# A change to a kernel

A Trainium2 kernel in raw Bass. Each change is traced through the code before it is run; then its result is given, and at the end why.

## The inputs

The reference program's inputs, by name, type and shape:

~~~text
x: float32 [256, 512]
src: int32 [8192]
dst: int32 [8192]
edge_attr_512: float32 [8192, 512]
node_vec1: float32 [256, 1]
L0_gnn_gcn_W: float32 [7, 512, 512]
L0_gnn_gcn_b: float32 [7, 512]
L0_gnn_norm_g: float32 [7, 512]
L0_gnn_norm_b: float32 [7, 512]
L0_gnn_vn_emb: float32 [512]
L0_gnn_vn_W1: float32 [6, 512, 512]
L0_gnn_vn_b1: float32 [6, 512]
L0_gnn_vn_g: float32 [6, 512]
L0_gnn_vn_beta: float32 [6, 512]
L0_gnn_vn_W2: float32 [6, 512, 512]
L0_gnn_vn_b2: float32 [6, 512]
L1_gnn_f_w1: float32 [64, 16]
L1_gnn_f_b1: float32 [16]
L1_gnn_f_w2: float32 [16, 16]
L1_gnn_f_b2: float32 [16]
L1_gnn_s1_w: float32 [4, 16, 512]
L1_gnn_s1_b: float32 [4, 512]
L1_gnn_b1_w: float32 [4, 16, 512]
L1_gnn_b1_b: float32 [4, 512]
L1_gnn_wq: float32 [4, 512, 512]
L1_gnn_bq: float32 [4, 512]
L1_gnn_wk: float32 [4, 512, 512]
L1_gnn_bk: float32 [4, 512]
L1_gnn_wv: float32 [4, 512, 512]
L1_gnn_bv: float32 [4, 512]
L1_gnn_wo: float32 [4, 512, 512]
L1_gnn_bo: float32 [4, 512]
L1_gnn_s2_w: float32 [4, 16, 512]
L1_gnn_s2_b: float32 [4, 512]
L1_gnn_b2_w: float32 [4, 16, 512]
L1_gnn_b2_b: float32 [4, 512]
L1_gnn_m_w1: float32 [4, 512, 512]
L1_gnn_m_b1: float32 [4, 512]
L1_gnn_m_w2: float32 [4, 512, 512]
L1_gnn_m_b2: float32 [4, 512]
L2_gnn_wc: float32 [512, 512]
L2_gnn_wn: float32 [512, 512]
L2_gnn_bias: float32 [512]
L3_gnn_path_coeffs: float32 [64]
L3_gnn_path_indices: int32 [64, 3]
~~~

## The kernel

This version passes the check below. Parts that the changes do not touch are left out, as marked.

~~~python
from contextlib import ExitStack
import concourse.bass as bass
import concourse.mybir as mybir
import numpy as np
F32 = mybir.dt.float32
BF16 = mybir.dt.bfloat16
I32 = mybir.dt.int32
ALU = mybir.AluOpType
ACT = mybir.ActivationFunctionType
AX = mybir.AxisListType
P = 128
N = 256
NT = N // P
D = 512
CT = D // P
# ... lines 16 to 19 left out
HEADS = 4
DH = D // HEADS
NF = 32
NC = 16
SEGS, EXT, PATHS = 16, 32, 64
SIZES = [10, 14, 14, 14, 12]
GROUPS = len(SIZES)
TG = max(SIZES)
# ... lines 28 to 43 stand in the diff
BY_ACT = 3
# ... lines 45 to 50 stand in the diff
DEN_SCALE = float(2.0 ** 40)
DEN_SHIFT = float(40 * np.log(2.0))
DEN_TINY = float(2.0 ** -60)
TWO_PI = 2 * np.pi
PI_A = 6.28125
PI_B = float(np.floor((TWO_PI - PI_A) * 2 ** 24) / 2 ** 24)
PI_C = float(TWO_PI - PI_A - PI_B)
# ... lines 58 to 61 left out
def column_table():
    at, col = {}, 0
    for name, n in COL_A + COL_B:
        at[name] = col
        col += CT * n
    return at, CT * sum(n for _, n in COL_A), CT * sum(n for _, n in COL_B)
# ... lines 68 to 71 left out
class Steps:
    def __init__(self, eng, sem):
        self.eng, self.sem, self.base, self.n = eng, sem, 0, 0
    def link(self, ins):
        self.mark(ins)
        self.await_marked()
    def mark(self, ins):
        self.n += 1
        ins.then_inc(self.sem, 1)
    def await_marked(self):
        self.eng.wait_ge(self.sem, self.base + self.n)
    def enter(self, it, per):
        self.outer, self.start, self.per = self.base, self.base + self.n, per
        self.base, self.n = it * per + self.start, 0
    def leave(self, times):
        assert self.n == self.per, self.n
        self.base, self.n = self.start, self.per * times
def gnn_stack_kernel(nc, A, out):
    COL, NCOL_A, NCOL_B = column_table()
    ctx = ExitStack()
    with ctx:
        def sb(name, shape, dt=F32):
            return ctx.enter_context(nc.sbuf_tensor(name, shape, dt))
        def sem(name):
            return ctx.enter_context(nc.semaphore(name))
        PS = ctx.enter_context(nc.psum_tensor("PS", [P, 8, 512], F32))
        def chunks(bank):
            return PS[:, bank:bank + 2, :].rearrange("p b (c n) -> p (b c) n", n=N)
        GW = TG * D
        big = sb("big", [P, 5 * GW])
        part = [big[:, i * GW:(i + 1) * GW].rearrange("p (j d) -> p j d", j=TG) for i in range(5)]
# ... lines 103 to 105 left out
        R = big[:, 3 * GW:3 * GW + 10 * 1024]
        spare = big[:, 3 * GW + 10 * 1024:5 * GW]
# ... lines 108 to 113 left out
        x = sb("x", [P, NT, D])
        h = sb("h", [P, NT, D])
        xn = sb("xn", [P, NT, D])
# ... lines 117 to 133 left out
        tail = sb("tail", [P, 8 * D])
        brow = tail[:, 0:4 * D]
        tabw = tail[:, 4 * D:6 * D].rearrange("q (i d) -> q i d", i=2)
        prod = tail[:, 0:RING * TG * EXT].rearrange("p (r j u) -> p r j u", r=RING, u=EXT)
        assert RING * TG * EXT <= 4 * D
        assert RING * TG * EXT + TG * P <= 8 * D
        prods = [tail[:, RING * TG * EXT:RING * TG * EXT + TG * P].rearrange("p (j q) -> p j q", q=P), sb("prods1", [P, TG, P])]
        hotd_xn = xn[:, :, :].rearrange("p t (i n) -> p (t i) n", n=N)
# ... lines 142 to 154 stand in the diff
        dst_f = sb("dst_f", [P, ET])
        dst_n = sb("dst_n", [P, ET])
        iota_f = sb("iota_f", [P, N])
        iota_b = sb("iota_b", [P, N], BF16)
        iota_p = sb("iota_p", [P, NT])
# ... lines 160 to 166 left out
        ident = sb("ident", [P, P])
# ... lines 168 to 173 left out
        zero, ln_tiny, den_shift, one, ln_eps = (consts[:, i:i + 1] for i in range(5))
# ... lines 175 to 212 left out
        path = sb("path", [1, (PATHS + AHEAD) * 4], I32)
        path_raw = sb("path_raw", [1, PATHS * 3], I32)
        coef = sb("coef", [P, PATHS])
        x_in, edges_in, par_in, gb_in = map(sem, ["x_in", "edges_in", "par_in", "gb_in"])
        noise_in, path_in, path_clear = map(sem, ["noise_in", "path_in", "path_clear"])
        w_in = [sem(f"w_in{i}") for i in range(6)]
        tabw_in = [sem(f"tabw_in{i}") for i in range(2)]
        x2_in = [sem(f"x2_in{g}") for g in range(GROUPS)]
        x1_in = [sem(f"x1_in{g}") for g in range(GROUPS)]
        h_kept = sem("h_kept")
        out_done = sem("out_done")
        zeroed, consts_set, edges_f, hot_ready, src_squared, src_hot, hot_used, cnt_set, cntT_done, cntT_set = map(
            sem, ["zeroed", "consts_set", "edges_f", "hot_ready", "src_squared", "src_hot", "hot_used", "cnt_set",
                  "cntT_done", "cntT_set"])
        par_turned, cols_set = map(sem, ["par_turned", "cols_set"])
        angle_set, emb_set, cond_a, cond_z, cond_e, cond_s, cond_b, cond_set = map(
            sem, ["angle_set", "emb_set", "cond_a", "cond_z", "cond_e", "cond_s", "cond_b", "cond_set"])
        st_set, ln_var, ln_est, ln_out, tr_done, yT_done = map(
            sem, ["st_set", "ln_var", "ln_est", "ln_out", "tr_done", "yT_done"])
        bias_added = sem("bias_added")
        dve_step, act_step, pool_step = sem("dve_step"), sem("act_step"), sem("pool_step")
        b1_in, hT_ready, vn_hidden, vn_var, vn_est, vn_act, vn_half, vn_set = map(
            sem, ["b1_in", "hT_ready", "vn_hidden", "vn_var", "vn_est", "vn_act", "vn_half", "vn_set"])
        indeg_done, md_ready, mdT_done, ex_ready, mex_ready, den_done, num_done, rec_est, z_ready, conv_done = map(
            sem, ["indeg_done", "md_ready", "mdT_done", "ex_ready", "mex_ready", "den_done", "num_done",
                  "rec_est", "z_ready", "conv_done"])
        tab_done, tab_ready, y_ready, yT_ready, q_done, k_done, v_done, q_ready, k_ready, v_ready = map(
            sem, ["tab_done", "tab_ready", "y_ready", "yT_ready", "q_done", "k_done", "v_done", "q_ready", "k_ready",
                  "v_ready"])
        sc_done, smax_ready, exp_ready, p_ready, pT_done, pT_act, pT_dve, o_done, o_ready, proj_done = map(
            sem, ["sc_done", "smax_ready", "exp_ready", "p_ready", "pT_done", "pT_act", "pT_dve", "o_done", "o_ready",
                  "proj_done"])
        up_done, up_ready, down_done = map(sem, ["up_done", "up_ready", "down_done"])
# ... lines 246 to 259 stand in the diff
        def rows(ap):
            return ap.rearrange("(c p) n -> p c n", p=P)
        def one_row(ap):
            return ap.rearrange("(a n) -> a n", a=1)
        def nodes(ap):
            return ap.rearrange("(t p) d -> p t d", p=P)
        @block.sync
        def _(sp):
            def load_w(i, weight, bias):
                sp.dma_start(wbuf[i], rows(weight)).then_inc(w_in[i], 16)
                if bias is not None:
                    sp.dma_start(bias_of(i), spread(one_row(bias))).then_inc(w_in[i], 16)
            def spread(row):
                return row.to_broadcast([P, D])
            def load_tab(i, b):
                ws, bs, wb, bb = [("s1_w", "s1_b", "b1_w", "b1_b"), ("s2_w", "s2_b", "b2_w", "b2_b")][i]
                for g in range(4):
                    weight, bias = ((ws, bs), (wb, bb))[g // 2]
                    sp.dma_start(tabw[32 * g:32 * g + NC, i, :], A["L1_gnn_" + weight][b, :, :]).then_inc(tabw_in[i], 16)
                    sp.dma_start(tabw[32 * g + NC:32 * g + NC + 1, i, :],
                                 A["L1_gnn_" + bias][bass.ds(b, 1), :]).then_inc(tabw_in[i], 16)
            sp.dma_start(src_i[:], A["src"].rearrange("(p t) -> p t", t=ET)).then_inc(edges_in, 16)
            sp.dma_start(dst_i[:], A["dst"].rearrange("(p t) -> p t", t=ET)).then_inc(edges_in, 16)
            sp.dma_start(emb, A["node_vec1"].rearrange("n a -> a n").to_broadcast([2 * NF, N])).then_inc(noise_in, 16)
            sp.dma_start(fw1[:], A["L1_gnn_f_w1"]).then_inc(noise_in, 16)
            sp.dma_start(fw2[:], A["L1_gnn_f_w2"]).then_inc(noise_in, 16)
            sp.dma_start(fb[:, 0:1], A["L1_gnn_f_b1"].rearrange("(n a) -> n a", a=1)).then_inc(noise_in, 16)
            sp.dma_start(fb[:, 1:2], A["L1_gnn_f_b2"].rearrange("(n a) -> n a", a=1)).then_inc(noise_in, 16)
            sp.dma_start(x[:], nodes(A["x"])).then_inc(x_in, 16)
            for tile, names in ((par_a, COL_A), (par_b, COL_B)):
                r = 0
                for name, n in names:
                    full = ("L1_gnn_" if name in ("bq", "bk", "m_b1") else "L0_gnn_") + name
                    a = A[full]
# ... lines 294 to 296 left out
            sp.dma_start(path_raw[:], A["L3_gnn_path_indices"].rearrange("(a k) c -> a (k c)", a=1)).then_inc(path_in, 16)
            sp.dma_start(coef[:], one_row(A["L3_gnn_path_coeffs"]).to_broadcast([P, PATHS])).then_inc(path_in, 16)
            load_w(0, A["L0_gnn_gcn_W"][0], A["L0_gnn_gcn_b"][0])
            load_w(1, A["L0_gnn_vn_W1"][0], None)
            load_w(2, A["L0_gnn_vn_W2"][0], None)
            sp.dma_start(b1_rows, A["L0_gnn_vn_b1"].rearrange("(a l) d -> a (l d)", a=1)).then_inc(b1_in, 16)
            for k, name in enumerate(("norm_g", "norm_b")):
                sp.dma_start(gb[:, k, :], A["L0_gnn_" + name][LAYERS - 1:LAYERS, :].to_broadcast([P, D])).then_inc(gb_in, 16)
            load_w(5, A["L1_gnn_wv"][0], A["L1_gnn_bv"][0])
            load_w(3, A["L1_gnn_wq"][0], None)
            load_w(4, A["L1_gnn_wk"][0], None)
            load_tab(0, 0)
            load_tab(1, 0)
            def edge_group(g):
# ... lines 311 to 318 stand in the diff
                sp.dma_start(wbuf[0], rows(A["L0_gnn_gcn_W"][bass.ds(l, 1)].rearrange("a k n -> (a k) n"))).then_inc(w_in[0], 16)
                sp.dma_start(bias_of(0), spread(A["L0_gnn_gcn_b"][bass.ds(l, 1), :])).then_inc(w_in[0], 16)
            with sp.Fori(1, LAYERS - 1) as l:
                conv_weights(l)
                sp.wait_ge(vn_hidden, l)
                sp.dma_start(wbuf[1], rows(A["L0_gnn_vn_W1"][bass.ds(l, 1)].rearrange("a k n -> (a k) n"))).then_inc(w_in[1], 16)
                sp.wait_ge(vn_half, l * 2)
                sp.dma_start(wbuf[2], rows(A["L0_gnn_vn_W2"][bass.ds(l, 1)].rearrange("a k n -> (a k) n"))).then_inc(w_in[2], 16)
            conv_weights(LAYERS - 1)
            sp.wait_ge(vn_hidden, LAYERS - 1)
            load_w(1, A["L1_gnn_m_w1"][0], None)
            sp.wait_ge(vn_half, (LAYERS - 1) * 2)
            load_w(2, A["L1_gnn_m_w2"][0], A["L1_gnn_m_b2"][0])
            sp.wait_ge(conv_done, 2 * LAYERS)
            sp.wait_ge(bias_added, LAYERS)
            load_w(0, A["L1_gnn_wo"][0], A["L1_gnn_bo"][0])
            def w_at(name, b):
                return rows(A["L1_gnn_" + name][bass.ds(b, 1)].rearrange("a k n -> (a k) n"))
            with sp.Fori(0, BLOCKS - 1) as b:
# ... lines 338 to 346 left out
                sp.dma_start(bias_of(5), spread(A["L1_gnn_bv"][bass.ds(b + 1, 1), :])).then_inc(w_in[5], 16)
# ... lines 348 to 352 left out
                sp.dma_start(bias_of(0), spread(A["L1_gnn_bo"][bass.ds(b + 1, 1), :])).then_inc(w_in[0], 16)
# ... lines 354 to 358 left out
                sp.dma_start(bias_of(2), spread(A["L1_gnn_m_b2"][bass.ds(b + 1, 1), :])).then_inc(w_in[2], 16)
            sp.wait_ge(q_done, 2 * BLOCKS)
            load_w(3, A["L2_gnn_wn"], None)
            sp.wait_ge(v_done, 2 * BLOCKS)
            sp.wait_ge(v_ready, 2 * BLOCKS)
            load_w(5, A["L2_gnn_wc"], A["L2_gnn_bias"])
            for t in range(NT):
                sp.wait_ge(h_ready, t + 1)
                sp.dma_start(nodes(h_rows)[:, t, :], h[:, t, :]).then_inc(h_kept, 16)
# ... lines 368 to 374 stand in the diff
            sp.wait_ge(final, 2)
            sp.dma_start(nodes(out)[:, 1, :], x[:, 1, :]).then_inc(out_done, 16)
            sp.wait_ge(out_done, 32)
        @block.gpsimd
        def _(pool):
            pool.memset(ident[:], 0.0).then_inc(zeroed, 1)
            pool.memset(ones[:], 1.0).then_inc(consts_set, 1)
            pool.memset(consts[:, 0:1], 0.0).then_inc(consts_set, 1)
            pool.memset(consts[:, 1:2], DEN_TINY).then_inc(consts_set, 1)
            pool.memset(consts[:, 2:3], DEN_SHIFT).then_inc(consts_set, 1)
            pool.memset(one, 1.0).then_inc(consts_set, 1)
            pool.memset(minus_half[:], -0.5).then_inc(consts_set, 1)
            pool.memset(ln_eps, LN_EPS).then_inc(consts_set, 1)
            pool.memset(condT[:], 1.0).then_inc(consts_set, 1)
            pool.iota(iota_f[:], pattern=[[1, N]], base=0, channel_multiplier=0,
                      allow_small_or_imprecise_dtypes=True).then_inc(consts_set, 1)
            pool.iota(iota_b[:], pattern=[[1, N]], base=0, channel_multiplier=0,
# ... lines 392 to 406 stand in the diff
                pool.memset(freq[half, 2:3], float(np.pi / 2) * k).then_inc(consts_set, 1)
            pool.wait_ge(zeroed, 1)
            pool.wait_ge(consts_set, CONSTS - 1)
            pool.affine_select(out=ident[:], in_=ident[:], compare_op=ALU.not_equal, fill=1.0, base=0,
                               pattern=[[-1, P]], channel_multiplier=1).then_inc(consts_set, 1)
            steps = Steps(pool, pool_step)
            link = steps.link
            pool.wait_ge(consts_set, CONSTS)
            pool.wait_ge(noise_in, 16 * 5)
            link(pool.tensor_scalar(freq[:, 0:1], freq_i[:], float(np.float32(TWO_PI / 16)), None, ALU.mult))
            link(pool.tensor_scalar(emb, emb, freq[:, 0:1], None, ALU.mult))
            link(pool.tensor_scalar(turns, emb, float(1 / TWO_PI), freq[:, 1:2], ALU.mult, ALU.add))
            link(pool.tensor_scalar(turns, turns, ROUND, None, ALU.add))
            link(pool.tensor_scalar(turns, turns, -ROUND, None, ALU.add))
            for third in (PI_A, PI_B, PI_C):
                link(pool.tensor_scalar(turn_part, turns, third, None, ALU.mult))
                link(pool.tensor_tensor(emb, emb, turn_part, ALU.subtract))
            link(pool.tensor_scalar(turns, emb, freq[:, 2:3], PI_CLIP, ALU.add, ALU.min))
# ... lines 425 to 439 left out
            def zero_sums(g):
                pool.memset(part[SUM_AT[g]][:, ZERO_CUT[1]:SIZES[g], :], 0.0).then_inc(acc_zero, 1)
            def fetch_sources(g):
                for j in range(SIZES[g]):
                    tile = START[g] + j
                    pool.indirect_dma_start(out=part[SOURCE_AT[g]][:, j, :], out_offset=None, in_=h_rows,
                                            in_offset=bass.IndirectOffsetOnAxis(ap=src_i[:, tile:tile + 1], axis=0)
# ... lines 447 to 449 left out
            zero_sums(0)
            inverse_root(LN_L3)
            pool.wait_ge(edges_in, 32)
            pool.wait_ge(h_kept, 16 * NT)
# ... lines 454 to 460 stand in the diff
                    fetch_sources(g + 1)
        @block.scalar
        def _(act):
            steps = Steps(act, act_step)
            def turned(tr):
# ... lines 466 to 468 left out
            def hot_turn(i, first):
                for k in range(HOT - BY_ACT, HOT):
                    if not first:
                        act.wait_ge(hot_used, i * HOT + (k + 1 - HOT))
                    act.activation(hot_s[:, k, :], iota_f[:], ACT.Square,
                                   bias=src_n[:, bass.ds(i * HOT + k, 1)]).then_inc(src_squared, 1)
                for k in range(HOT - BY_ACT, HOT):
                    n = k + 1 - (HOT - BY_ACT)
                    act.wait_ge(src_squared, i * BY_ACT + n)
                    act.activation(hot_s[:, k, :], hot_s[:, k, :], ACT.Relu, bias=one, scale=-1.0).then_inc(src_hot, 1)
            act.preload_act_table_set("natural_log_exp_and_others")
            act.wait_ge(consts_set, CONSTS)
# ... lines 481 to 485 left out
            act.activation(emb, turns, ACT.Sin, bias=zero[0:2 * NF, :]).then_inc(emb_set, 1)
            act.preload_act_table_set("natural_log_exp_and_others")
            act.wait_ge(cond_z, 1)
            act.activation(ce, cz, ACT.Exp, bias=zero[0:NC, :], scale=-1.0).then_inc(cond_e, 1)
            def layer0(l, first):
                for b in turned(l):
                    for c in (2 * b, 2 * b + 1):
                        if first:
                            act.activation(hT[:, c, :], chunks(0)[:, c, :], ACT.Relu, bias=zero).then_inc(hT_ready, 1)
                        else:
                            act.activation(hT[:, c, :], chunks(0)[:, c, :], ACT.Relu,
                                           bias=cols[:, bass.ds(l * CT + (COL["norm_b"] - CT + c), 1)],
                                           scale=cols[:, bass.ds(l * CT + (COL["norm_g"] - CT + c), 1)],
                                           accum_out=hsum[:, c:c + 1]).then_inc(hT_ready, 1)
                for b in range(2):
                    act.wait_ge(mdT_done, l * 2 + (b + 1))
                    act.activation(ex[:, :, b * N:(b + 1) * N], halves(6 + b), ACT.Exp, bias=zero).then_inc(ex_ready, 1)
                for b in range(2):
                    act.wait_ge(den_done, l * 2 + (b + 1))
                    steps.link(act.activation(rec[:, 2 * b:2 * b + 2, :], chunks(0)[:, 2 * b:2 * b + 2, :], ACT.Ln,
                                              bias=ln_tiny, scale=DEN_SCALE))
                    act.activation(rec[:, 2 * b:2 * b + 2, :], rec[:, 2 * b:2 * b + 2, :], ACT.Exp, bias=den_shift,
                                   scale=-1.0).then_inc(rec_est, 1)
# ... lines 509 to 511 left out
            for g in range(4):
                act.activation(condT[32 * g:32 * g + NC, :], PS[0:NC, 7, 0:N], ACT.Identity, bias=fb[:, 1:2]).then_inc(cond_set, 1)
# ... lines 514 to 517 left out
            def table(k, t):
                for part in range(2):
                    act.wait_ge(tab_done, k * 4 + (2 * t + part + 1))
                    act.activation(tab[:, part, t, :], PS[:, 4 + 2 * part + t, :], ACT.Identity,
                                   bias=zero if part else one).then_inc(tab_ready, 1)
            def y_turned(k, bank):
                for t in range(NT):
                    act.wait_ge(yT_done, k * 2 + (t + 1))
                    for i in range(1 + t):
                        some = slice(2 * i, 2 * i + 2) if t else slice(0, CT)
# ... lines 528 to 530 left out
            def block1(b, last):
                y_turned(b * 2, 2)
                for hd in range(HEADS):
                    act.wait_ge(q_done, b * 2 + (hd // 2 + 1))
                    act.activation(qT[:, hd, :], chunks(0)[:, hd, :], ACT.Identity,
                                   bias=cols[:, bass.ds(b * CT + (COL["bq"] + hd), 1)]).then_inc(q_ready, 1)
                for t in range(NT):
                    act.wait_ge(smax_ready, b * 2 + (t + 1))
                    for hd in range(HEADS):
                        k = t * HEADS + hd
                        act.activation(prob[:, t, hd, :], prob[:, t, hd, :], ACT.Exp,
                                       bias=nmax[:, k:k + 1]).then_inc(exp_ready, 1)
                for i in range(2):
                    act.wait_ge(pT_done, b * 4 + (2 * i + 1))
                    act.activation(probT[:, 0, 2 * i:2 * i + 2, :], chunks(4)[:, 2 * i:2 * i + 2, :],
                                   ACT.Copy).then_inc(pT_act, 1)
                for i in range(2):
                    act.wait_ge(o_done, b * 2 + (i + 1))
                    act.activation(oT[:, 2 * i:2 * i + 2, :], chunks(0)[:, 2 * i:2 * i + 2, :], ACT.Copy).then_inc(o_ready, 1)
# ... lines 550 to 552 left out
                for c in range(CT):
                    act.wait_ge(up_done, b * 2 + (c // 2 + 1))
                    act.activation(mT[:, c, :], chunks(2)[:, c, :], ACT.Relu,
                                   bias=cols[:, bass.ds(b * CT + (COL["m_b1"] + c), 1)]).then_inc(up_ready, 1)
                if not last:
# ... lines 558 to 564 left out
            for t in range(NT):
                act.wait_ge(tr_done, TR_L2 * 2 + (t + 1))
                act.activation(hT[:, :, t * P:(t + 1) * P], turned_tile(t), ACT.Relu, bias=zero).then_inc(yT_ready, 1)
            for t in range(NT):
                act.wait_ge(beta_done, t + 1)
                act.activation(v[:, t, :], PS[:, 2 + t, :], ACT.Copy).then_inc(beta_ready, 1)
            def hot(g, j):
                tile = START[g] + j
                act.activation(hotd(j), iota_f[:], ACT.Square, bias=dst_n[:, tile:tile + 1]).then_inc(hot_squared, 1)
                act.wait_ge(hot_squared, tile + 1)
                act.activation(hotd(j), hotd(j), ACT.Relu, bias=one, scale=-1.0).then_inc(hotd_ready, 1)
# ... lines 576 to 605 stand in the diff
                return pe.matmul(o, lhsT, rhs, start=start, stop=stop)
            with pe.Fori(0, ET // HOT) as i:
                for k in range(HOT):
                    pe.wait_ge(hot_ready, i * (2 * HOT - BY_ACT) + (k + 1 + min(k + 1, HOT - BY_ACT)))
                    if k >= HOT - BY_ACT:
                        pe.wait_ge(src_hot, i * BY_ACT + (k + 1 - (HOT - BY_ACT)))
                    for s in range(NT):
                        ins = pe.matmul(PS[:, 2 + s, 0:N], hot_s[:, k, s * P:(s + 1) * P], hot_d[:, k, :],
                                        start=False, stop=True, skip_group_check=True)
                    ins.then_inc(hot_used, 1)
            pe.wait_ge(consts_set, CONSTS)
            pe.wait_ge(par_in, 16 * (len(COL_A) + len(COL_B)))
            pe.transpose(PS[:, 0, 0:NCOL_A], par_a, ident[0:NCOL_A, 0:NCOL_A]).then_inc(par_turned, 1)
            pe.transpose(PS[:, 1, 0:NCOL_B], par_b, ident[0:NCOL_B, 0:NCOL_B]).then_inc(par_turned, 1)
# ... lines 620 to 626 left out
            def turn(tr, ready, value):
                for t in range(NT):
                    pe.wait_ge(ready, value + (t + 1))
                    for c in range(CT):
                        ins = pe.transpose(chunks(0)[:, c, t * P:(t + 1) * P], xn[:, t, c * P:(c + 1) * P], ident[:])
                        if t == NT - 1 and c % 2:
                            ins.then_inc(tr_done, 1)
            def dense(bank, inT, i, done, ready, value):
                for t in range(NT):
                    for c in range(CT):
                        if t == 0 and c % 2 == 0 and ready is not None:
# ... lines 638 to 786 left out
            def turn_tile(t):
                pe.wait_ge(ln_out, OUT_L2 * 2 + (t + 1))
                for c in range(CT):
                    ins = pe.transpose(turned_tile(t)[:, c, :], xn[:, t, c * P:(c + 1) * P], ident[:])
# ... lines 791 to 807 left out
                for t in range(NT):
                    ins = mm(PS[:, 6 + s, :], cntT[:, t, s * P:(s + 1) * P], v[:, t, :], t == 0, t == NT - 1)
                ins.then_inc(gamma_done, 1)
            def add_tile(g, j):
                for t in range(NT):
# ... lines 813 to 846 stand in the diff
            link = steps.link
            carried = []
            def carry():
                carried.append(0)
                dve.memset(idle[0:1, len(carried):len(carried) + 1], 0.0)
            def stats(t, inp):
                return dve.bn_stats(st[:, t, :], inp[:, t, :])
            def aggregate(n, t):
# ... lines 855 to 857 left out
                dve.tensor_scalar(var[:, t:t + 1], mv[:, t, 1:2], LN_EPS, None, ALU.add).then_inc(ln_var, 1)
# ... lines 859 to 866 left out
            def normalise(n, t, inp):
                dve.wait_ge(ln_est, n * 2 + (t + 1))
                dve.tensor_scalar(xn[:, t, :], inp[:, t, :], mv[:, t, 0:1], rstd[:, t:t + 1],
                                  ALU.subtract, ALU.mult).then_inc(ln_out, 1)
            def residual(t, bank, done, value, to):
                dve.wait_ge(done, value + (t + 1))
                link(dve.tensor_tensor(to[:, t, :], PS[:, bank + t, :], to[:, t, :], ALU.add))
                stats(t, to).then_inc(st_set, 1)
            def add_bias(i, to):
                for t in range(NT):
                    ins = dve.tensor_tensor(to[:, t, :], to[:, t, :], bias_of(i), ALU.add)
                ins.then_inc(bias_added, 1)
            dve.memset(path[:], 0).then_inc(path_clear, 1)
# ... lines 880 to 882 left out
            dve.tensor_scalar(dst_n[:], dst_i[:], -1.0, None, ALU.mult).then_inc(edges_f, 1)
            dve.tensor_scalar(src_n[:], src_i[:], -1.0, None, ALU.mult).then_inc(edges_f, 1)
            dve.memset(PS[:, 2:4, :], 0.0).then_inc(edges_f, 1)
            dve.wait_ge(edges_f, 5)
            dve.wait_ge(consts_set, CONSTS)
            def hot(tile, k):
                if k < HOT - BY_ACT:
                    dve.tensor_scalar(hot_s[:, k, :], iota_b[:], src_f[:, bass.ds(tile, 1)], None, ALU.is_equal).then_inc(hot_ready, 1)
                dve.tensor_scalar(hot_d[:, k, :], iota_b[:], dst_f[:, bass.ds(tile, 1)], None, ALU.is_equal).then_inc(hot_ready, 1)
# ... lines 892 to 905 left out
            dve.tensor_copy(cols[:, NCOL_A:], PS[:, 1, 0:NCOL_B]).then_inc(cols_set, 1)
            dve.wait_ge(cols_set, 2)
            dve.wait_ge(path_in, 32)
            dve.wait_ge(path_clear, 1)
            table = path[0:1, :].rearrange("a (r k) -> a r k", k=4)
# ... lines 911 to 928 stand in the diff
                    ins = dve.tensor_tensor_reduce(out=scrap[:, c, :], in0=PS[:, bank, k * P:(k + 1) * P], in1=ident[:],
                                                   scale=1.0, scalar=0.0, op0=ALU.mult, op1=ALU.add, accum_out=into[:, c:c + 1])
                return ins
            dve.wait_ge(cond_a, 1)
            dve.tensor_scalar(cz, PS[0:NC, 6, 0:N], fb[:, 0:1], None, ALU.add).then_inc(cond_z, 1)
            def layer0(l, first):
                layer_norm(l, x if first else h)
                dve.wait_ge(hT_ready, l * CT + CT)
                def par(name, at=0, n=CT):
                    return cols[:, bass.ds(l * CT + (COL[name] - CT + at), n)]
# ... lines 939 to 942 left out
                else:
                    link(dve.tensor_tensor(hmax_b[:], hmax[:], par("vn_b2"), ALU.add))
# ... lines 945 to 948 left out
                    dve.tensor_scalar(vvar[:, 0:1], vmv[:, 1:2], LN_EPS, None, ALU.add).then_inc(vn_var, 1)
                    link(own_columns(VN_HIDDEN, vcen, 0, CT))
                    link(dve.scalar_tensor_tensor(out=vcen[:], in0=vcen[:], scalar=vmv[:, 0:1], in1=par("vn_g"),
                                                  op0=ALU.subtract, op1=ALU.mult))
                    dve.wait_ge(vn_est, l)
                    link(dve.scalar_tensor_tensor(out=vhid[:], in0=vcen[:], scalar=vvar[:, 1:2], in1=par("vn_beta"),
                                                  op0=ALU.mult, op1=ALU.add))
                    dve.tensor_scalar(vhid[:], vhid[:], 0.0, None, ALU.max).then_inc(vn_act, 1)
                for b in range(2):
                    two = slice(2 * b, 2 * b + 2)
                    if first:
                        link(dve.tensor_tensor(vmax[:, two], hmax[:, two], vn[:, two], ALU.add))
                    else:
                        dve.wait_ge(vn_half, l * 2 + (b - 1))
                        link(own_columns(VN_OUT + b, vraw, 2 * b, 2))
                        dve.tensor_tensor(vn[:, two], vraw[:, two], par("vn_b2", 2 * b, 2), ALU.add).then_inc(vn_set, 1)
# ... lines 965 to 973 left out
                def message(b):
                    half = slice(b * N, (b + 1) * N)
                    dve.wait_ge(mdT_done, l * 2 + (b + 1))
                    dve.wait_ge(ex_ready, l * 2 + (b + 1))
                    dve.tensor_tensor(mex[:, :, half], halves(6 + b), ex[:, :, half], ALU.mult).then_inc(mex_ready, 1)
# ... lines 979 to 999 left out
                if first:
# ... lines 1001 to 1011 left out
                    dve.tensor_tensor(cz, cz, ce, ALU.mult).then_inc(cond_s, 1)
# ... lines 1013 to 1043 left out
            for t in range(NT):
                dve.wait_ge(st_set, LN_L1_IN * 2 + (t + 1))
                link(dve.bn_aggr(mv[:, t, :], st[:, t, :]))
                dve.tensor_scalar(var_in[:, t:t + 1], mv[:, t, 1:2], LN_EPS, None, ALU.add).then_inc(ln_var, 1)
                link(dve.tensor_scalar(h[:, t, :], x[:, t, :], mv[:, t, 0:1], 0.0, ALU.subtract, ALU.max))
                stats(t, h).then_inc(st_set, 1)
            def first_var(t):
                dve.wait_ge(st_set, LN_BLOCK * 2 + (t + 1))
                link(dve.bn_aggr(mv[:, t, :], st[:, t, :]))
                dve.scalar_tensor_tensor(out=var[:, t:t + 1], in0=var_in[:, t:t + 1], scalar=ln_eps,
                                         in1=mv[:, t, 1:2], op0=ALU.mult, op1=ALU.add).then_inc(ln_var, 1)
            def cond_norm(k, t, variance=None):
# ... lines 1056 to 1064 left out
                dve.scalar_tensor_tensor(out=xn[:, t, :], in0=xn[:, t, :], scalar=rstd[:, t:t + 1],
                                         in1=tab[:, 1, t, :], op0=ALU.mult, op1=ALU.add).then_inc(y_ready, 1)
            def block1(b, last):
# ... lines 1068 to 1070 left out
                for hd in range(HEADS):
                    dve.wait_ge(k_done, b * 2 + (hd // 2 + 1))
                    dve.tensor_scalar(kT[:, hd, :], chunks(4)[:, hd, :], cols[:, bass.ds(b * CT + (COL["bk"] + hd), 1)],
                                      None, ALU.add).then_inc(k_ready, 1)
                for t in range(NT):
# ... lines 1076 to 1084 left out
                    four = slice(t * HEADS, (t + 1) * HEADS)
                    dve.tensor_scalar(nmax[:, four], smax[:, four], -1.0, None, ALU.mult).then_inc(smax_ready, 1)
                for t in range(NT):
                    four = slice(t * HEADS, (t + 1) * HEADS)
                    for hd in range(HEADS):
                        k = t * HEADS + hd
                        dve.wait_ge(exp_ready, b * 8 + (k + 1))
                        ins = dve.tensor_tensor_reduce(out=prob[:, t, hd, :], in0=prob[:, t, hd, :],
                                                       in1=cnt[:, t, :], scale=1.0, scalar=0.0,
                                                       op0=ALU.mult, op1=ALU.add, accum_out=den[:, k:k + 1])
                    link(ins)
                    link(dve.tensor_scalar(den[:, four], den[:, four], TINY, None, ALU.max))
                    link(dve.reciprocal(rden[:, four], den[:, four]))
                    for hd in range(HEADS):
                        k = t * HEADS + hd
                        dve.tensor_scalar(prob[:, t, hd, :], prob[:, t, hd, :], rden[:, k:k + 1], None,
                                          ALU.mult).then_inc(p_ready, 1)
# ... lines 1102 to 1104 left out
                    dve.tensor_tensor(v[:, t, :], PS[:, t, :], bias_of(5), ALU.add).then_inc(v_ready, 1)
# ... lines 1106 to 1110 left out
                    residual(t, 2, proj_done, b * 2, h)
                    cond_norm(b * 2 + 1, t)
                dve.wait_ge(w_in[2], b * 32 + ((LAYERS - 1) * 16 + 32))
                carry()
                add_bias(2, h)
# ... lines 1116 to 1122 stand in the diff
                for t in range(NT):
                    residual(t, 0, down_done, b * 2, x if last else h)
                    if last:
                        aggregate(LN_L2, t)
                        normalise(LN_L2, t, x)
# ... lines 1128 to 1131 left out
            for t in range(NT):
                dve.wait_ge(ln_est, LN_L1_IN * 2 + (t + 1))
                ins = dve.tensor_scalar(h[:, t, :], h[:, t, :], rstd_in[:, t:t + 1], None, ALU.mult)
# ... lines 1135 to 1144 left out
            for t in range(NT):
                dve.wait_ge(alpha_done, t + 1)
                ins = dve.tensor_tensor(x[:, t, :], PS[:, 4 + t, :], x[:, t, :], ALU.add)
            link(ins)
            for t in range(NT):
                dve.wait_ge(gamma_done, t + 1)
                link(dve.scalar_tensor_tensor(out=x[:, t, :], in0=PS[:, 6 + t, :], scalar=outrec[:, t:t + 1],
                                              in1=x[:, t, :], op0=ALU.mult, op1=ALU.add))
                stats(t, x).then_inc(st_set, 1)
            for t in range(NT):
                aggregate(LN_L3, t)
                link(dve.tensor_scalar(xn[:, t, :], x[:, t, :], mv[:, t, 0:1], 0.0, ALU.subtract, ALU.max))
            for t in range(NT):
# ... lines 1158 to 1204 stand in the diff
_OUTS = [((N, D), "float32")]
def kernel(**inputs):
    import numpy as _np
    import concourse.bacc as _bacc
    from concourse import mybir as _mybir
# ... lines 1210 to 1221 left out
~~~

## The check

Each version is built for the chip and then run in the instruction-level simulator with its race detector on. The run must end, and the outputs must be finite and agree with the reference within bounds. A version can fail by a data race, a semaphore race, a deadlock, NaN or inf, wrong values, a read of memory that it has not written, or a refusal by the build. The simulator fills memory that was never written with NaN and refuses most reads of bytes that still belong to an earlier tile.

## Change 1, to the kernel above

~~~diff
--- before.py
+++ after.py
@@ -28,16 +28,20 @@
 START = [sum(SIZES[:g]) for g in range(GROUPS + 1)]
 assert START[GROUPS] == ET
 RING = 4
-SETS = 5
-SUMMED = PATHS - 4 * SETS
-SUMMED_FIRST = 16
-SUMMED_PER_SET = (SUMMED - SUMMED_FIRST) // (SETS - 1)
-assert SUMMED_FIRST + SUMMED_PER_SET * (SETS - 1) == SUMMED
-STEPS = 2 * SUMMED
+SETS = 8
+SETS_OF = [8, 6, 5, 5, 5]
+FIRST_SET_ROW = PATHS - 4 * SETS
+SUMMED_OF = [PATHS - 4 * n for n in SETS_OF]
+CUTS = [[4, 8, 12, 16, 20, 24, 28, 32], [8, 16, 20, 24, 28, 40], [16, 23, 30, 37, 44], [16, 23, 30, 37, 44],
+        [14, 22, 25, 28, 28]]
+assert all(len(c) == n for c, n in zip(CUTS, SETS_OF))
+SPLIT_ROWS, SPLIT_TILE = SUMMED_OF[-1] - CUTS[-1][-1], SIZES[-1] // 2
+SET_AT = [sum(SETS_OF[:g]) for g in range(GROUPS + 1)]
+STEP_AT = [2 * sum(SUMMED_OF[:g]) for g in range(GROUPS)] + [2 * sum(SUMMED_OF) + 2 * SPLIT_ROWS]
 EDGE_AT = [0, 3, 0, 3, 0]
 SOURCE_AT = [1, 4, 2, 1, 4]
 SUM_AT = [2, 1, 4, 2, 1]
-SPREAD_AT = 3
+SUMS_AT = 3
 ZERO_CUT = (2, 8)
 HOT = 8
 FILL, FILL_L1_IN = 6, (11, 6, 1)
@@ -45,6 +49,7 @@
 LN_EPS = 1e-5
 MSG_EPS = 1e-7
 AHEAD = 2
+OUT_ORDER = [0, 2, 3, 1, 4, 5, 6, 7]
 CONSTS = 18
 MASKED = -1e30
 TINY = 1e-30
@@ -142,13 +147,8 @@
         hotd_more = sb("hotd_more", [P, TG - 4, N])
         def hotd(j):
             return hotd_xn[:, j, :] if j < 4 else hotd_more[:, j - 4, :]
-        rows_all = spare[:, N:N + 3 * PATHS].bitcast(I32)
-        lane = sb("lane", [P, 1])
-        negcol = sb("negcol", [P, 2, SETS])
         setcoef = sb("setcoef", [P, SETS])
-        place = part[SPREAD_AT].rearrange("p j d -> p (j d)")
-        spread_rows = place[:, 0:SETS * D].rearrange("p (s h n) -> p s h n", s=SETS, n=N)
-        set_sums = place[:, SETS * D:SETS * D + SETS * N].rearrange("p (s n) -> p s n", s=SETS)
+        set_sums = part[SUMS_AT].rearrange("p j d -> p (j d)")[:, 0:SETS * N].rearrange("p (s n) -> p s n", s=SETS)
         dst_i = region(2)[:, 0:ET].bitcast(I32)
         src_i = sb("src_i", [P, ET], I32)
         src_f, src_n = (region(2)[:, i * ET:(i + 1) * ET] for i in (2, 3))
@@ -246,14 +246,16 @@
         beta_done, beta_ready, alpha_done, gamma_done = map(sem, ["beta_done", "beta_ready", "alpha_done", "gamma_done"])
         h_ready, hot_squared, hotd_ready, acc_zero, path_step, tile_summed, final = map(
             sem, ["h_ready", "hot_squared", "hotd_ready", "acc_zero", "path_step", "tile_summed", "final"])
-        segment_in, lanes_set, negcol_set, set_ready, set_used, place_squared, place_ready, sums_out = map(
-            sem, ["segment_in", "lanes_set", "negcol_set", "set_ready", "set_used", "place_squared", "place_ready", "sums_out"])
+        set_ready, set_used, setcoef_set, sums_out, sums_turned = map(
+            sem, ["set_ready", "set_used", "setcoef_set", "sums_out", "sums_turned"])
         h_rows = nc.dram_tensor("h_rows", (N, D), F32, kind="Internal").ap()
         block = ctx.enter_context(nc.Block())
         def halves(bank):
             return PS[:, bank, :].rearrange("p (t d) -> p t d", t=NT)
         def turned_tile(bank):
             return PS[:, bank, :].rearrange("p (c n) -> p c n", c=CT)
+        def set_bank(k):
+            return PS[:, k, 0:N] if k >= 2 else PS[:, k + 2, N:2 * N]
         def bias_of(i):
             k = min(i, 3)
             return brow[:, k * D:(k + 1) * D]
@@ -311,8 +313,6 @@
                 rows_of = A["edge_attr_512"].rearrange("(p t) d -> p t d", t=ET)
                 sp.dma_start(part[EDGE_AT[g]][:, 0:SIZES[g], :], rows_of[:, START[g]:START[g + 1], :]).then_inc(x2_in[g], 16)
             edge_group(0)
-            sp.dma_start(rows_all, A["L3_gnn_path_indices"].rearrange("(a k) c -> a (k c)", a=1).to_broadcast([P, 3 * PATHS])
-                         ).then_inc(segment_in, 16)
             def conv_weights(l):
                 sp.wait_ge(conv_done, l * 2)
                 sp.wait_ge(bias_added, l)
@@ -368,7 +368,7 @@
             sp.wait_ge(x1_in[0], 16 * SIZES[0])
             edge_group(1)
             for g in range(2, GROUPS):
-                sp.wait_ge(path_step, (g - 1) * STEPS)
+                sp.wait_ge(path_step, STEP_AT[g - 1])
                 edge_group(g)
             sp.wait_ge(final, 1)
             sp.dma_start(nodes(out)[:, 0, :], x[:, 0, :]).then_inc(out_done, 16)
@@ -392,15 +392,8 @@
                       allow_small_or_imprecise_dtypes=True).then_inc(consts_set, 1)
             pool.iota(iota_p[:], pattern=[[P, NT]], base=0, channel_multiplier=1,
                       allow_small_or_imprecise_dtypes=True).then_inc(consts_set, 1)
-            for q in range(4):
-                pool.wait_ge(consts_set, 10)
-                if q:
-                    pool.wait_ge(lanes_set, q)
-                pool.iota(lane[EXT * q:EXT * (q + 1), :], pattern=[[0, 1]], base=0, channel_multiplier=-1,
-                          allow_small_or_imprecise_dtypes=True).then_inc(lanes_set, 1)
             for k in range(2):
                 half = slice(NF * k, NF * (k + 1))
-                pool.wait_ge(lanes_set, 4)
                 pool.wait_ge(consts_set, 11 + 3 * k)
                 pool.iota(freq_i[half, :], pattern=[[0, 1]], base=1, channel_multiplier=1).then_inc(consts_set, 1)
                 pool.memset(freq[half, 1:2], 0.25 * k).then_inc(consts_set, 1)
@@ -454,7 +447,7 @@
             fetch_sources(0)
             fetch_sources(1)
             for g in range(1, GROUPS):
-                pool.wait_ge(path_step, g * STEPS)
+                pool.wait_ge(path_step, STEP_AT[g])
                 zero_sums(g)
                 if g + 1 < GROUPS:
                     pool.wait_ge(tile_summed, START[g])
@@ -576,30 +569,20 @@
             def zero_sums(g):
                 cut = part[SUM_AT[g]][:, ZERO_CUT[0]:ZERO_CUT[1], :].rearrange("p j d -> p (j d)")
                 act.activation(cut, zero.to_broadcast([P, (ZERO_CUT[1] - ZERO_CUT[0]) * D]), ACT.Copy).then_inc(acc_zero, 1)
-            def place_rows():
-                for s in range(SETS):
-                    for half in range(2):
-                        at = spread_rows[:, s, half, :]
-                        act.activation(at, iota_f[:], ACT.Square, bias=negcol[:, half, s:s + 1]).then_inc(place_squared, 1)
-                        act.wait_ge(place_squared, 2 * s + half + 1)
-                        act.activation(at, at, ACT.Relu, bias=one, scale=-1.0).then_inc(place_ready, 1)
             act.wait_ge(h_ready, NT)
             zero_sums(0)
             for j in range(SIZES[0]):
                 hot(0, j)
             for g in range(1, GROUPS):
-                act.wait_ge(path_step, g * STEPS)
+                act.wait_ge(path_step, STEP_AT[g])
                 zero_sums(g)
-                if g == GROUPS - 1:
-                    act.wait_ge(negcol_set, 1)
-                    place_rows()
                 for j in range(SIZES[g]):
                     act.wait_ge(tile_summed, min(START[g - 1] + j + 1, START[g]))
                     hot(g, j)
-            for s in range(SETS):
-                act.wait_ge(set_used, (GROUPS - 1) * SETS + s + 1)
-                act.activation(set_sums[:, s, :], PS[:, 2 + s, 0:N], ACT.Copy,
-                               scale=setcoef[:, s:s + 1]).then_inc(sums_out, 1)
+            act.wait_ge(setcoef_set, 1)
+            for k in OUT_ORDER:
+                act.wait_ge(set_used, SET_AT[GROUPS - 1] + max(0, k - (SETS - SETS_OF[-1]) + 1))
+                act.activation(set_sums[:, k, :], set_bank(k), ACT.Copy, scale=setcoef[:, k:k + 1]).then_inc(sums_out, 1)
         @block.tensor
         def _(pe):
             def mm(o, lhsT, rhs, start, stop):
@@ -813,34 +796,36 @@
                     ins = pe.matmul(PS[:, t, :], hotd(j)[:, t * P:(t + 1) * P], part[SUM_AT[g]][:, j, :],
                                     start=False, stop=True, skip_group_check=True)
                 ins.then_inc(tile_summed, 1)
-            def sum_group(g):
-                pe.wait_ge(path_step, (g + 1) * STEPS)
-                for j in range(SIZES[g]):
+            def sum_tiles(g, lo, hi, step):
+                pe.wait_ge(path_step, step)
+                for j in range(lo, hi):
                     add_tile(g, j)
-            def sum_set(g, s):
-                n = g * SETS + s
+            def sum_set(g, i):
+                n = SET_AT[g] + i
                 pe.wait_ge(set_ready, n + 1)
                 for j in range(SIZES[g]):
                     pe.wait_ge(hotd_ready, START[g] + j + 1)
-                    ins = pe.matmul(PS[:, 2 + s, 0:N], prods[n % 2][:, j, :], hotd(j),
+                    ins = pe.matmul(set_bank(SETS - SETS_OF[g] + i), prods[n % 2][:, j, :], hotd(j),
                                     start=False, stop=True, skip_group_check=True)
                 ins.then_inc(set_used, 1)
-            def spread_set(s):
-                pe.wait_ge(place_ready, 2 * SETS)
-                pe.wait_ge(sums_out, s + 1)
-                for t in range(NT):
-                    pe.matmul(PS[:, t, :], set_sums[:, s, t * P:(t + 1) * P],
-                              spread_rows[:, s, :, :].rearrange("p h n -> p (h n)"),
-                              start=False, stop=True, skip_group_check=True)
+            def turn_sums(lo, hi):
+                for n in range(lo, hi):
+                    pe.wait_ge(sums_out, hi)
+                    k = OUT_ORDER[n]
+                    for t in range(NT):
+                        ins = pe.transpose(set_bank(k)[:, t * P:(t + 1) * P], set_sums[:, k, t * P:(t + 1) * P], ident[:])
+                    ins.then_inc(sums_turned, 1)
             for g in range(GROUPS):
                 if g:
-                    sum_group(g - 1)
-                for s in range(SETS):
-                    sum_set(g, s)
-                    if g == GROUPS - 1 and s:
-                        spread_set(s - 1)
-            spread_set(SETS - 1)
-            sum_group(GROUPS - 1)
+                    sum_tiles(g - 1, 0, SIZES[g - 1], STEP_AT[g])
+                for i in range(SETS_OF[g]):
+                    sum_set(g, i)
+                    if g == GROUPS - 1 and i:
+                        turn_sums((0, 2, 4, 5)[i - 1], (2, 4, 5, 6)[i - 1])
+            turn_sums(6, 7)
+            sum_tiles(GROUPS - 1, 0, SPLIT_TILE, STEP_AT[GROUPS - 1] + 2 * SUMMED_OF[-1])
+            turn_sums(7, 8)
+            sum_tiles(GROUPS - 1, SPLIT_TILE, SIZES[-1], STEP_AT[GROUPS])
         @block.vector
         def _(dve):
             steps = Steps(dve, dve_step)
@@ -911,18 +896,12 @@
             raw = path_raw[0:1, :].rearrange("a (r k) -> a r k", k=3)
             dve.tensor_scalar(table[:, 0:PATHS, 0:2], raw[:, :, 0:2], EXT, None, ALU.mult)
             link(dve.tensor_scalar(table[:, AHEAD:, 2:3], raw[:, :, 2:3], EXT, None, ALU.mult))
-            def set_places():
-                dve.wait_ge(lanes_set, 4)
-                dve.wait_ge(segment_in, 16)
-                segment_of = rows_all.rearrange("p (s q c) -> p s q c", q=4, c=3)[:, SUMMED // 4:, :, 2]
-                coef_of = coef[:, SUMMED:].rearrange("p (s q) -> p s q", q=4)
+            def set_coefs():
+                coef_of = coef[:, FIRST_SET_ROW:].rearrange("p (s q) -> p s q", q=4)
                 for q in range(4):
                     quarter = slice(EXT * q, EXT * (q + 1))
-                    dve.tensor_scalar(negcol[quarter, 0, :], segment_of[quarter, :, q], -float(EXT), lane[quarter, 0:1],
-                                      ALU.mult, ALU.add)
                     ins = dve.tensor_copy(setcoef[quarter, :], coef_of[quarter, :, q])
-                link(ins)
-                dve.tensor_scalar(negcol[:, 1, :], negcol[:, 0, :], float(N), None, ALU.add).then_inc(negcol_set, 1)
+                ins.then_inc(setcoef_set, 1)
             def own_columns(bank, into, first, n):
                 for k in range(n):
                     c = first + k
@@ -1116,7 +1095,7 @@
                 dve.wait_ge(bias_added, b * 2 + (LAYERS + 2))
                 if last:
                     link(dve.tensor_tensor(x[:], x[:], h[:], ALU.add))
-                    set_places()
+                    set_coefs()
                     for t in range(NT):
                         dve.wait_ge(cntT_done, 1)
                         dve.tensor_copy(cntT[:, t, :], PS[:, 4 + t, 0:N]).then_inc(cntT_set, 1)
@@ -1158,47 +1137,74 @@
                 dve.wait_ge(ln_est, LN_L3 * 2 + (t + 1))
                 dve.tensor_scalar(h[:, t, :], xn[:, t, :], rstd[:, t:t + 1], None, ALU.mult).then_inc(h_ready, 1)
             dve.memset(PS[:, 0:NT, :], 0.0)
-            dve.memset(PS[:, 2:2 + SETS, 0:N], 0.0)
+            dve.memset(PS[:, 2:8, 0:N], 0.0)
+            dve.memset(PS[:, 2:4, N:2 * N], 0.0)
             regs = [[dve.alloc_register(f"path{u}_{k}") for k in range(4)] for u in range(RING)]
+            def load_rows(row, n_rows):
+                dve.load([r for four in regs[0:n_rows] for r in four], path[0:1, row * 4:(row + n_rows) * 4])
+                return [[dve.snap(r, min_val=0, max_val=(SEGS - 1) * EXT) for r in four[0:3]] for four in regs[0:n_rows]]
             for g in range(GROUPS):
                 dve.wait_ge(x2_in[g], 16)
                 dve.wait_ge(x1_in[g], 16 * SIZES[g])
                 n = SIZES[g]
                 xs, xe, sums = (part[at[g]][:, 0:n, :] for at in (SOURCE_AT, EDGE_AT, SUM_AT))
-                def load_rows(row, n_rows):
-                    dve.load([r for four in regs[0:n_rows] for r in four], path[0:1, row * 4:(row + n_rows) * 4])
-                    return [[dve.snap(r, min_val=0, max_val=(SEGS - 1) * EXT) for r in four[0:3]] for four in regs[0:n_rows]]
-                def add_product(row, i3):
-                    o = sums[:, :, bass.ds(i3, EXT)]
-                    dve.tensor_tensor(o, o, prod[:, row % RING, 0:n, :], ALU.add)._wait_ge(
-                        path_step, g * STEPS + 2 * row + 1).then_inc(path_step, 1)
-                def summed_rows(lo, hi):
+                step = [STEP_AT[g]]
+                product_at, added_at = {}, {}
+                def product(row, tiles, i1, i2):
+                    dve.scalar_tensor_tensor(
+                        out=prod[:, row % RING, tiles, :], in0=xs[:, tiles, bass.ds(i1, EXT)], scalar=coef[:, row:row + 1],
+                        in1=xe[:, tiles, bass.ds(i2, EXT)], op0=ALU.mult, op1=ALU.mult).then_inc(path_step, 1)
+                    step[0] += 1
+                    product_at[row] = step[0]
+                def add_product(row, tiles, i3):
+                    o = sums[:, tiles, bass.ds(i3, EXT)]
+                    dve.tensor_tensor(o, o, prod[:, row % RING, tiles, :], ALU.add)._wait_ge(
+                        path_step, max(product_at[row], added_at.get(row - 1, 0))).then_inc(path_step, 1)
+                    step[0] += 1
+                    added_at[row] = step[0]
+                def summed_rows(lo, hi, tiles=slice(0, n), tiles_at_first=None):
                     for first in range(lo, hi, 4):
                         rows_at = load_rows(first, min(4, hi - first))
                         for row, (i1, i2, i3) in enumerate(rows_at, first):
                             if row >= AHEAD:
-                                add_product(row - AHEAD, i3)
-                            if row < SUMMED:
-                                dve.scalar_tensor_tensor(
-                                    out=prod[:, row % RING, 0:n, :], in0=xs[:, :, bass.ds(i1, EXT)],
-                                    scalar=coef[:, row:row + 1], in1=xe[:, :, bass.ds(i2, EXT)],
-                                    op0=ALU.mult, op1=ALU.mult).then_inc(path_step, 1)
-                def set_rows(s):
-                    if g * SETS + s >= 2:
-                        dve.wait_ge(set_used, g * SETS + s - 1)
-                    for q, (i1, i2, _) in enumerate(load_rows(SUMMED + 4 * s, 4)):
-                        ins = dve.tensor_tensor(prods[(g * SETS + s) % 2][:, 0:n, q * EXT:(q + 1) * EXT],
+                                if row - AHEAD >= lo or tiles_at_first is None:
+                                    add_product(row - AHEAD, tiles, i3)
+                                elif tiles_at_first:
+                                    add_product(row - AHEAD, tiles_at_first, i3)
+                            if row < SUMMED_OF[g]:
+                                product(row, tiles, i1, i2)
+                def set_rows(i):
+                    at = SET_AT[g] + i
+                    if at >= 2:
+                        dve.wait_ge(set_used, at - 1)
+                    row = FIRST_SET_ROW + 4 * (SETS - SETS_OF[g] + i)
+                    for q, (i1, i2, _) in enumerate(load_rows(row, 4)):
+                        ins = dve.tensor_tensor(prods[at % 2][:, 0:n, q * EXT:(q + 1) * EXT],
                                                 xs[:, :, bass.ds(i1, EXT)], xe[:, :, bass.ds(i2, EXT)], ALU.mult)
                     ins.then_inc(set_ready, 1)
                 set_rows(0)
                 dve.memset(part[SUM_AT[g]][:, 0:ZERO_CUT[0], :], 0.0).then_inc(acc_zero, 1)
                 summed_rows(0, AHEAD)
                 dve.wait_ge(acc_zero, (g + 1) * 3)
-                summed_rows(AHEAD, SUMMED_FIRST)
-                for s in range(1, SETS):
-                    set_rows(s)
-                    summed_rows(SUMMED_FIRST + SUMMED_PER_SET * (s - 1), SUMMED_FIRST + SUMMED_PER_SET * s)
-                summed_rows(SUMMED, SUMMED + AHEAD)
+                summed_rows(AHEAD, CUTS[g][0])
+                for i in range(1, SETS_OF[g]):
+                    set_rows(i)
+                    summed_rows(CUTS[g][i - 1], CUTS[g][i])
+                last = CUTS[g][-1]
+                if last == SUMMED_OF[g]:
+                    summed_rows(last, last + AHEAD)
+                else:
+                    every, some = slice(0, n), slice(0, SPLIT_TILE)
+                    summed_rows(last, SUMMED_OF[g] + AHEAD, some, every)
+                    added_at.clear()
+                    summed_rows(last, SUMMED_OF[g] + AHEAD, slice(SPLIT_TILE, n), False)
+                assert step[0] == STEP_AT[g + 1]
+            for at, k in enumerate(OUT_ORDER):
+                dve.wait_ge(sums_turned, at + 1)
+                turned = set_bank(k).rearrange("p (t c) -> p t c", t=NT)
+                for q, (_, _, i3) in enumerate(load_rows(FIRST_SET_ROW + 4 * k + AHEAD, 4)):
+                    o = x[:, :, bass.ds(i3, EXT)]
+                    link(dve.tensor_tensor(o, o, turned[:, :, q * EXT:(q + 1) * EXT], ALU.add))
             for t in range(NT):
                 dve.wait_ge(tile_summed, ET)
                 dve.tensor_tensor(x[:, t, :], PS[:, t, :], x[:, t, :], ALU.add).then_inc(final, 1)
~~~

### Trace

1. Hunks, in the diff's order:
   - Constants: `SETS` becomes 8, with per-group `SETS_OF`, `CUTS`, `STEP_AT` and `SPLIT_TILE`; `OUT_ORDER` is added.
   - Buffers: `rows_all`, `lane`, `negcol` and `spread_rows` go. `setcoef` becomes [P, 8], and `set_sums` sits at the head of `part[3]`.
   - Semaphores: `setcoef_set` and `sums_turned` come in; the lane, segment and place ones go. `set_bank` maps 8 sums into banks 2 to 7.
   - sync and gpsimd: thresholds become `STEP_AT`; the segment DMA and lane iotas go.
   - scalar: `place_rows` goes, and the output loop follows `OUT_ORDER`.
   - tensor: `turn_sums` transposes replace `spread_set`, and the last group's sum is split.
   - vector: `set_coefs`, PSUM memsets, rewritten product/add bookkeeping, and a loop adding turned sums into `x`.

2. Constants. `SUMMED_OF` = [32, 40, 44, 44, 44] and `SET_AT` = [0, 8, 14, 19, 24, 29]. `SPLIT_ROWS` = 44 - 28 = 16 and `SPLIT_TILE` = 6. `STEP_AT` = [0, 64, 144, 232, 320, 440]. The CUTS lengths are 8, 6, 5, 5, 5, so the assert holds.

3. Does the step count meet `assert step[0] == STEP_AT[g + 1]`? Group 0 has 32 products and 32 adds, 64. In group 4, rows 0 to 27 give 28 products and 26 adds, 54. The first split call starts at row 28: `tiles_at_first` is a slice object, hence truthy, so rows 26 and 27 are added over every tile. It makes 16 products and 18 adds, reaching 88, step 408. The second call passes `False`, which is not None and not truthy, so 26 and 27 are not added twice; it makes 16 + 16, reaching 440. The assert holds, and PE's `STEP_AT[GROUPS - 1] + 2 * SUMMED_OF[-1]` = 408 is exactly the end of the first half.

4. Are the adds ordered? First trips: P0=1, P1=2, A0=3, P2=4, A1=5, P3=6, A2=7. A2 waits max(product_at[2]=4, added_at[1]=5) = 5, equal to the old 2*2+1. P4 rewrites slot 0, read by A0, and follows A2's wait of 5, so A0 is done. In the second split half, A28 waits the new `product_at[28]` (410 at most), a count reached only after the whole first half. `added_at.clear()` loses nothing. At a group change, A0's wait for the new product covers every previous add. PE reads tiles 0:6 of the sum while DVE writes 6:12, which are disjoint.

5. Row loads. `range(16, 23, 4)` loads 4 and 3 rows; the final loop's k=7 loads rows 62 to 65 of 66. `table[:, AHEAD:, 2:3]` is shifted by 2, so `FIRST_SET_ROW + 4 * k + AHEAD` gives the segment of row 32 + 4k + q. Columns 0 and 1 of rows 64 and 65 are zero from `memset(path[:], 0)`. In bounds.

6. Set-to-row mapping. Group 4, i=0: row 32 + 4*3 = 44, bank `set_bank(3)`, where `SUMMED_OF` ends. Group 1, i=0: row 40, set 2. No row is lost or doubled. `set_rows` waits `set_used >= at - 1`, so set at-2 has been used before `prods[at % 2]` is rewritten.

7. PSUM. Set 0 is bank 2 columns 256:512, set 1 bank 3 columns 256:512, sets 2 to 7 the left halves. The two memsets cover exactly those. Bank 7 was read by DVE's own gamma adds earlier; beta in banks 2 and 3 was copied by ACT into `v`, which gamma uses, before `gamma_done`. Matmuls use `start=False` on zeros, and the PSUM page of the Trainium skill says accumulating onto zero and overwriting agree, so the bits do not matter.

8. Does a transpose clear bits under a live sum? The skill says a `first_mm` write clears the whole bank. Bank 2 holds sets 0 and 2: set 0 ends after group 0, set 2 after group 1; their transposes come in group 4. Bank 3 holds sets 1 and 3: set 3's last matmul is `sum_set(4, 0)`, while the transposes of 3 and 1 come after `sum_set(4, 2)`. Clearing touches bits, not data, so the neighbouring half survives. Closed.

9. ACT against PE. `max(0, k - 3 + 1)`: k=0, 2 wait set_used 24; k=3 waits 25; k=1 follows it in the queue; k=7 waits 29. `turn_sums(0, 2)` waits `sums_out` 2 and `turn_sums(2, 4)` waits 4, so both halves of a shared bank have been read before either is overwritten. `set_sums` lies in `part[3]`, last read as edges of group 3; ACT passed `path_step` 320 first, and no group-4 buffer is 3.

10. Deadlock? PE at i=1 waits for ACT's first two copies. ACT first finishes `hot(4, j)`, needing `tile_summed` of group 3, which PE did before the sets of 4, and `setcoef_set`, given once in the last block. Then i=2 needs set_used 25, i=3 needs 26, i=4 needs 27, `turn_sums(6, 7)` needs 28, and the last needs 29; all are already incremented. DVE awaits `sums_turned` only after its 440 steps. No cycle.

11. DVE against PE in a shared bank. Reading k=0 in bank 2 may follow `sums_turned >= 1`, while PE next writes k=2 there. `set_rows(4)` waited set_used 27, incremented by `sum_set(4, 2)`, after `turn_sums(0, 2)` in PE's program order; the skill says matmuls complete in that order. Ordered. Bank 3: reading k=3 needs only `sums_turned >= 3`, and PE writes k=1 into the other half as count 4. No printed semaphore orders that pair. The bytes are disjoint, and PE issues it back to back with k=3 once `sums_out` is 4, while DVE still has 34 first-half and 32 second-half instructions after `set_rows(4)`. Overlap in time would need PE or ACT to fall behind by all of that. It remains a possible bank conflict only if ordering is judged per bank without timing.

12. Layout and operands. The transpose of `set_sums[:, k, t * P:(t + 1) * P]` puts nodes on partitions and 128 (q, column) values on the free axis; `turned[:, :, q * EXT:(q + 1) * EXT]` matches `x[:, :, ds(i3, 32)]`. One PSUM and one SBUF input is legal on VectorE. `setcoef` row 32q+e, column s is coef[32 + 4s + q], as the scale needs. Each add to `x` is linked, so repeated segments accumulate.

13. Other waits. `edge_group(g)` waits `STEP_AT[g-1]`, the end of group g-2, which used the same edge buffer. `zero_sums(g)` waits `STEP_AT[g]`, after the source buffer it reuses. With the lane iotas gone, `consts_set` still counts 11 before `11 + 3 * k` at k=0. Space: `set_sums` fits 2048 of 7168 columns; `setcoef` grows by 12 bytes while `lane` and `negcol` leave.

14. Forecast: the arithmetic, ring, layout and waits hold. The riskiest new access is DVE's read of set 3 in bank 3 beside PE's write of set 1. Values are unaffected; time separation through the long second half of group 4 keeps the two apart. A pass is expected, with that bank pair the main remaining risk.

Verdict before the run: it passes the check (chance of passing: 80 in 100).

### Result

The version failed with a data race.

~~~text
PsumBankConflict: PSUM bank conflict (core 0): DVE READ(PS) and the earlier PE WRITE(PS) both use PSUM bank 3, partitions 0-31, and nothing orders them: the earlier instruction is PE instruction #1572 and engine DVE is only synchronized with PE instructions through #1570.
Prior Instruction I-2796 :  PE Matmult out=[dt.float32@PS_set+1920:[[4096, 128], [1, 128]]] in=[dt.float32@ident_set:[[128, 128], [1, 128]], dt.float32@big_set+21888:[[35840, 128], [1, 128]]] start_tensor_calc=True stop_tensor_calc=True is_transpose=True tile_size=(128, 128) tile_position=(0, 0)  update:S[sums_turned]++1
Current Instruction I-11800 : DVE TensorTensor out=[dt.float32@x_set:R[DVE_tmp_11803][[1024, 128], [512, 2], [1, 32]]] in=[dt.float32@x_set:R[DVE_tmp_11803][[1024, 128], [512, 2], [1, 32]], dt.float32@PS_set+1536:[[4096, 128], [128, 2], [1, 32]]] op=AluOpType.add  update:S[dve_step]++1
~~~

## Trying a fix

Step 11 found this pair. `PS_set+1536` is set 3, read after three `sums_turned` counts, through PE #1570; `PS_set+1920` is set 1's second transpose, #1572, giving count 4. Disjoint halves still share bank 3, and time is no ordering, so the read must wait for 4.

~~~diff
--- before.py
+++ after.py
@@ -1201,5 +1201,5 @@
                 assert step[0] == STEP_AT[g + 1]
             for at, k in enumerate(OUT_ORDER):
-                dve.wait_ge(sums_turned, at + 1)
+                dve.wait_ge(sums_turned, max(at + 1, 4))
                 turned = set_bank(k).rearrange("p (t c) -> p t c", t=NT)
                 for q, (_, _, i3) in enumerate(load_rows(FIRST_SET_ROW + 4 * k + AHEAD, 4)):
~~~

`OUT_ORDER` turns sets 0, 2, 3 and 1 first, so count 4 follows every transpose into shared banks 2 and 3; sets 4 to 7 have a bank each. PE needs only `set_ready` 27 and four `sums_out` for that count, all reached without this loop, so no deadlock comes in. No count or buffer changes. The remaining risk is a fault that the stop at the third set hid, such as a wrong value in the later sets or at the output. Chance of passing: 90 in 100.

The patched version passed the check.

The run confirms the cure: the read of set 3 now follows both set 1 transposes; the patched version was not run on a chip. It orders more than needed: positions 0 and 1 also wait for 4, although the bank 2 reads need no order against `turn_sums(2, 4)`. "PE needs only `set_ready` 27 and four `sums_out`" is false: `sum_tiles` also waits for `path_step` 320, and `sum_set` for `hotd_ready`. Those arrive without the loop too.

## Why change 1 failed

The PSUM page of the Trainium skill says to guard by bank and quadrant: a TensorE write and a VectorE read there at the same time raise an error, even at disjoint columns, and the read can be wrong. Before the change each set had its own bank, and in this stage DVE read only PE's final sums, after `tile_summed` reached `ET`. Whether the two would overlap on a chip is not run; 66 DVE steps make it unlikely.

The trace in hindsight. Step 11 found the exact pair: "No printed semaphore orders that pair." It then let the 34 and 32 DVE instructions stand as separation, and made the conflict depend on "if ordering is judged per bank without timing". Step 14 forecast a pass on that timing. Its "Values are unaffected" is false as a reason: disjoint columns do not protect a read that collides in the bank, and only separation in time would. The trace never established that elapsed work counts as order; the message shows that the checker asks what DVE is synchronized with. The printed code was enough: `set_rows(4)` waits for `set_used` 27, raised before `turn_sums(2, 4)` is issued, so that wait cannot stand in for the fourth count.

The bank 2 half of step 11 holds: count 27 follows `turn_sums(0, 2)` in PE order.

To carry over. When two results share one PSUM bank and quadrant, and another engine reads one while TensorE may write the other, require a semaphore order between that read and each such write, whichever comes first; disjoint columns and long work in between are not order.
